# A change to a kernel

A Trainium2 kernel in Tile for eight cores. Each change is traced through the code before it is run; then its result is given, and at the end why.

## The reference

~~~python
import numpy as np
import jax
import jax.numpy as jnp
def _softmax(x, axis=-1):
    return jax.nn.softmax(x, axis=axis)
def _gelu(x):
    return jax.nn.gelu(x, approximate=True)
def _silu(x):
    return jax.nn.silu(x)
def _sigmoid(x):
    return jax.nn.sigmoid(x)
def _layernorm(x, axis=-1, eps=1e-05):
    m = jnp.mean(x, axis=axis, keepdims=True)
    v = jnp.var(x, axis=axis, keepdims=True)
    return (x - m) / jnp.sqrt(v + eps)
def _scatter_add(tgt, idx, src, axis=0):
    return tgt.at[idx].add(src)
def _segment_sum(src, seg, n):
    return jax.ops.segment_sum(src, seg, n)
kernel_name = 'mk_seq_postln_d1_jaxref_r4_cfb98f'
def setup_float32(seed: int=0):
    np.random.seed(seed)
    _w = jnp.asarray
    def _L0_attn_setup():
        import jax, jax.numpy as jnp
        import numpy as np
        B, T, C = (8, 512, 256)
        key = jax.random.key(0)
        ks = jax.random.split(key, 5)
        s_in = 1.0 / np.sqrt(C)
        s3 = 1.0 / np.sqrt(3 * C)
        return {'x': jax.random.normal(ks[0], (B, T, C), dtype=jnp.float32), 'w_attn': jax.random.normal(ks[1], (C, 3 * C), dtype=jnp.float32) * s_in, 'b_attn': jnp.zeros((3 * C,), dtype=jnp.float32), 'w_proj': jax.random.normal(ks[2], (C, C), dtype=jnp.float32) * s_in, 'b_proj': jnp.zeros((C,), dtype=jnp.float32)}
    _L0_attn_in = _L0_attn_setup()
    def _L0_ffn_setup():
        import jax, jax.numpy as jnp
        import numpy as np
        CAPACITY_RATIO = 0.75
        key = jax.random.key(0)
        k1, k2, k3 = jax.random.split(key, 3)
        B, L, D = (4, 2048, 256)
        x = jax.random.normal(k1, (B, L, D), dtype=jnp.float32)
        w_router = jax.random.normal(k2, (D,), dtype=jnp.float32) * 0.02
        w_block = jax.random.normal(k3, (D, D), dtype=jnp.float32) * 0.02
        return {'x': x, 'w_router': w_router, 'w_block': w_block}
    _L0_ffn_in = _L0_ffn_setup()
    _d = {'L0_attn_x': _L0_attn_in['x'], 'L0_attn_w_attn': _L0_attn_in['w_attn'], 'L0_attn_b_attn': _L0_attn_in['b_attn'], 'L0_attn_w_proj': _L0_attn_in['w_proj'], 'L0_attn_b_proj': _L0_attn_in['b_proj'], 'L0_ffn_w_router': _L0_ffn_in['w_router'], 'L0_ffn_w_block': _L0_ffn_in['w_block']}
    _x0 = _d['L0_attn_x']
    _d['L0_attn_x'] = jax.random.normal(jax.random.fold_in(jax.random.key(0), 1), (2, 4096, 256), dtype=_x0.dtype)
    del _x0
    return _d
def reference_float32(L0_attn_x, L0_attn_w_attn, L0_attn_b_attn, L0_attn_w_proj, L0_attn_b_proj, L0_ffn_w_router, L0_ffn_w_block):
    def _L0_attn_ref(x, w_attn, b_attn, w_proj, b_proj):
        import jax, jax.numpy as jnp
        import numpy as np
        B, T, C = (8, 512, 256)
        Bv, Tv, Cv = x.shape
        qkv = x @ w_attn + b_attn
        q, k, v = jnp.split(qkv, 3, axis=-1)
        mask = jnp.where(jnp.tril(jnp.ones((Tv, Tv), dtype=jnp.bool_)), 0.0, -10000000000.0)
        attn = jnp.einsum('btc,bsc->bts', q, k) / jnp.sqrt(jnp.float32(Cv)) + mask
        attn = jax.nn.softmax(attn, axis=-1)
        out = jnp.einsum('bts,bsc->btc', attn, v)
        return out @ w_proj + b_proj
    def _L0_ffn_ref(x, w_router, w_block):
        import jax, jax.numpy as jnp
        import numpy as np
        CAPACITY_RATIO = 0.75
        B, L, D = x.shape
        k = max(1, int(L * CAPACITY_RATIO))
        scores = jnp.einsum('bld,d->bl', x, w_router)
        _, top_idx = jax.lax.top_k(scores, k)
        selected = jnp.take_along_axis(x, top_idx[:, :, None], axis=1)
        processed = jax.nn.gelu(jnp.einsum('bkd,de->bke', selected, w_block))
        batch_idx = jnp.arange(B)[:, None]
        out = x.at[batch_idx, top_idx].set(processed)
        return out
    x = L0_attn_x
    x = _layernorm(x + _L0_attn_ref(x, L0_attn_w_attn, L0_attn_b_attn, L0_attn_w_proj, L0_attn_b_proj), axis=-1)
    x = _layernorm(x + _L0_ffn_ref(x, L0_ffn_w_router, L0_ffn_w_block), axis=-1)
    return x
_drawn_inputs = setup_float32
def setup_float32(seed=0):
    import zlib
    import numpy as np
    out = dict(_drawn_inputs(seed))
    spreads = {'L0_attn_b_attn': (0.0, 0.1), 'L0_attn_b_proj': (0.0, 0.1)}
    factors = {}
    for name, (base, spread) in spreads.items():
        noise = np.random.default_rng([zlib.crc32(name.encode()), seed]).standard_normal(out[name].shape)
        drawn = base * np.exp(spread * noise) if base else spread * noise
        out[name] = jnp.asarray(drawn.astype(out[name].dtype))
    for name, factor in factors.items():
        out[name] = (out[name] * factor).astype(out[name].dtype)
    return out
def setup_inputs():
    return {k: jnp.asarray(v).astype(jnp.bfloat16) for k, v in setup_float32(0).items()}
def reference(**inputs):
    out = reference_float32(**{k: v.astype(jnp.float32) for k, v in inputs.items()})
    return jax.tree.map(lambda v: v.astype(jnp.bfloat16), out)
~~~

## The kernel

This version passes the check below. Parts that the changes do not touch are left out, as marked.

~~~python
from concourse import mybir, bass
import concourse.tile as tile
from concourse.libnrt import PhysicalAddress, logical_to_physical_core_id
from concourse.kernels.custom_comms.operand import get_peer_info
F32 = mybir.dt.float32
BF = mybir.dt.bfloat16
I32 = mybir.dt.int32
A = mybir.AluOpType
AF = mybir.ActivationFunctionType
ET = mybir.EngineType
AX = mybir.AxisListType
GROUPS = [list(range(8))]
KSEL = 3072
EPS = 1e-5
VW = 260
GC = 0.044715
GK = 0.7978845608028654
SAFE = 55.0
def input_shard_spec():
    return {}
def _phys(arm, r):
    p = logical_to_physical_core_id(arm.logical - arm.logical % 8 + r, arm.node_id_4, trn_type="TRN2")
    return PhysicalAddress.from_phys(p, node_id=arm.node_id_4) if isinstance(p, int) else p
def kernel(tc, ins, outs):
    nc = tc.nc
    x = ins["L0_attn_x"]
    out = outs[0]
    w_attn, b_attn = ins["L0_attn_w_attn"], ins["L0_attn_b_attn"]
    w_proj, b_proj = ins["L0_attn_w_proj"], ins["L0_attn_b_proj"]
# ... lines 30 to 36 stand in the diff
            tc.psum_pool(name="psM", bufs=1) as psM, \
            tc.manual_schedule():
        pid = nc.sync.partition_id()
        wqk_in = cp.tile([128, 2, 512], BF, name="wqk_in")
        wv_in = cp.tile([128, 2, 256], BF, name="wv_in")
        wp = cp.tile([128, 2, 256], BF, name="wp")
        wblk = cp.tile([128, 2, 256], BF, name="wblk")
        bq = cp.tile([128, 2], BF, name="bq")
        bv = cp.tile([128, 2], BF, name="bv")
        bp = cp.tile([1, 256], BF, name="bp")
        wr = cp.tile([1, 256], BF, name="wr")
        xc = [cp.tile([128, 4, 256], BF, name=f"xc{b}") for b in range(2)]
        xo = [cp.tile([128, 4, 256], BF, name=f"xo{b}") for b in range(2)]
# ... lines 50 to 52 left out
        def ld(t, view):
            nc.sync.dma_start(out=t[:], in_=view[bass.ds(pid, 1)].rearrange("r p g c -> p (r g) c"))
        S.dma_start(out=wqk_in[:], in_=wa3[:, :, 0:512])
        ld(xc[0], xc_view[0])
        ld(xo[0], xo_view[0])
        S.dma_start(out=wv_in[:], in_=wa3[:, :, 512:768])
        nc.sync.dma_start(out=wp[:], in_=w_proj.rearrange("(h p) n -> p h n", p=128))
        ld(xc[1], xc_view[1])
        S.dma_start(out=bq[:], in_=b_attn[0:256].rearrange("(h p) -> p h", p=128))
        ld(xo[1], xo_view[1])
        nc.sync.dma_start(out=bv[:], in_=b_attn[512:768].rearrange("(h p) -> p h", p=128))
        nc.sync.dma_start(out=bp[:], in_=b_proj.rearrange("(o n) -> o n", o=1))
        nc.sync.dma_start(out=wr[:], in_=w_r.rearrange("(o n) -> o n", o=1))
        nc.sync.dma_start(out=wblk[:], in_=w_b.rearrange("(h p) n -> p h n", p=128))
        onesb = cp.tile([128, 128], BF, name="onesb")
        V.memset(onesb[:], 1.0)
        ident = cp.tile([128, 128], BF, name="ident")
        G.affine_select(ident[:], onesb[:], [[-1, 128]], A.is_equal, 0.0, base=0, channel_multiplier=1)
        ones32 = cp.tile([128, 128], F32, name="ones32")
        V.memset(ones32[:], 1.0)
        halfb = cp.tile([128, 1], BF, name="halfb")
        V.memset(halfb[:], 0.5)
        pidv = V.partition_id()
        rtab = cp.tile([128, 8], F32, name="rtab")
        G.iota(rtab[:], [[1, 8]], base=0, channel_multiplier=0, allow_small_or_imprecise_dtypes=True)
        rcol = cp.tile([128, 1], F32, name="rcol")
        V.tensor_copy(rcol[:], rtab[:, bass.ds(pidv, 1)])
        ident32 = cp.tile([128, 128], F32, name="ident32")
        G.affine_select(ident32[:], ones32[:], [[-1, 128]], A.is_equal, 0.0, base=0, channel_multiplier=1)
# ... lines 82 to 90 stand in the diff
        GT = [cp.tile([128, 2, 512], BF, name=f"GT{b}") for b in range(2)]
# ... lines 92 to 310 stand in the diff
        ffn_done = [0, 0]
        for b in range(2):
            G.memset(cnt[b][:], 0.0)
        npb = [0]
        def emit_S(grp):
            b, g, kind, gp = grp
            ps = psS.tile([128, 8, 128], F32, name="s")
            q0 = g * 128
# ... lines 319 to 346 stand in the diff
            if kind == "A":
                if part == 1:
# ... lines 349 to 367 stand in the diff
            V.scalar_tensor_tensor(h_[:], av[:, 0:256], rD[:, 0:1], xb[b][:, g, :], A.mult, A.add)
# ... lines 369 to 386 stand in the diff
            G.tensor_scalar(r2[:], rp[:, 0:1], 2.0, None, A.mult)
            yield
            x1b = wk.tile([128, 256], BF, name="x1b")
            S.activation(x1b[:], h_[:], AF.Identity, bias=nb[:, 0:1], scale=rp[:, 0:1])
            dg = wk.tile([128, 128], F32, name="dg")
            V.tensor_scalar(dg[:], ident32[:], sc[b][e][:, ei:ei + 1], None, A.mult)
            G.tensor_scalar(yu[b][g][:], h_[:], rp[:, 1:2], nb[:, 1:2], A.mult, A.add)
            yield
            pr = psM.tile([128, 128], F32, name="m")
            T.matmul(pr[:], ones32[:], dg[:], start=True, stop=True)
            S.copy(row[b][:, g * 128:(g + 1) * 128], pr[:])
            yield
            pt = psM.tile([128, 2, 128], BF, name="m")
            for h in range(2):
                T.transpose(pt[:, h, :], x1b[:, h * 128:(h + 1) * 128], ident[:])
            x1T = wk.tile([128, 2, 128], BF, name="x1T")
            V.tensor_copy(x1T[:], pt[:])
            yield
            u = psM.tile([128, 256], F32, name="u")
            for h in range(2):
                T.matmul(u[:], x1T[:, h, :], wblk[:, h, :], start=h == 0, stop=h == 1)
            sq = wk.tile([128, 256], F32, name="sq")
            S.activation(sq[:], u[:], AF.Square)
            V.scalar_tensor_tensor(sq[:], sq[:], 1.0 / GC, u[:], A.add, A.mult)
            yield
            th = sq
            S.activation(th[:], sq[:], AF.Tanh, scale=GK * GC)
            yield
            V.scalar_tensor_tensor(th[:], th[:], 1.0, u[:], A.add, A.mult)
            z = wk.tile([128, 256], F32, name="z")
            V.scalar_tensor_tensor(z[:], h_[:], r2[:, 0:1], th[:], A.mult, A.add)
            bs2 = wk.tile([128, 6], F32, name="bs2")
            mv2 = wk.tile([128, 2], F32, name="mv2")
            V.bn_stats(bs2[:], z[:])
            V.bn_aggr(mv2[:], bs2[:])
            rz = wk.tile([128, 1], F32, name="rz")
            nz = wk.tile([128, 1], F32, name="nz")
            G.tensor_scalar(rz[:], mv2[:, 1:2], 4.0 * EPS, None, A.add)
            G.tensor_tensor(rz[:], rz[:], mhalf[:, 0:1], A.pow)
            G.tensor_scalar(nz[:], rz[:], mv2[:, 0:1], -1.0, A.mult, A.mult)
            yield
            ys = z
# ... lines 429 to 486 stand in the diff
                cc.wait_inc(cc.sems[0], inc, acquire=[sx[b][e][:]])
# ... lines 488 to 496 stand in the diff
        def finish(b):
            for n in range(4):
                V.tensor_scalar(sel[b][:, n:n + 1], cnt[b][:, n:n + 1], KSEL - 0.25 - nhalf[b][n], None, A.is_lt)
            ov = out[b].rearrange("(g p r) c -> g p r c", g=4, p=128)
            with tc.collective(replica_groups=GROUPS, shared_outs=[t[:] for t in rb[b]], sems=4, stream=f"send{b}") as cc:
                for g in range(4):
                    V.scalar_tensor_tensor(rb[b][g][:, 0, :], dz[b][g][:], sel[b][:, g:g + 1], yu[b][g][:], A.mult, A.add)
                for arm in tc.SwitchCoreId([ET.Pool, ET.SP]):
                    me = arm.logical % 8
                    root = _phys(arm, 0)
                    if me:
                        p = get_peer_info(arm.pa, root)
                        for g in range(4):
                            cc.remote_dma(rb[b][g][:, me], rb[b][g][:, 0], remote_sem=cc.sems[g], pid=p.peer_pid,
                                          routing_id=p.peer_routing_id, dma_engine_mask=p.peer_dma_mask)
                    else:
                        n = sum(bin(get_peer_info(_phys(arm, r), root).peer_dma_mask).count("1") for r in range(1, 8))
                        cc.wait_entry_barrier(synchronizes=[t[:] for t in rb[b]])
                        for g in range(4):
                            cc.wait_inc(cc.sems[g], n, acquire=[rb[b][g][:]])
                            nc.sync.dma_start(out=ov[g], in_=rb[b][g][:])
            yield
        def advance():
            for gen in list(gens):
                try:
                    next(gen)
                except StopIteration:
                    gens.remove(gen)
        groups = []
        for b in range(2):
            for g in range(4):
                groups += [(b, g, "A", g), (b, g, "B", g)] + [(b, g, "F", gp) for gp in range(g)]
        pend = None
        def run_AV(pend, last):
            pg, pP = pend
            emit_AV(pg, pP, 0, last)
            if pg[2] == "F":
                advance()
            emit_AV(pg, pP, 1, last)
# ... lines 536 to 546 stand in the diff
            advance()
~~~

## The check

Each version is built for the chip and then run in the instruction-level simulator with its race detector on. The run must end, and the outputs must be finite and agree with the reference within bounds. A version can fail by a data race, a semaphore race, a deadlock, NaN or inf, wrong values, a read of memory that it has not written, or a refusal by the build. The simulator fills memory that was never written with NaN and refuses most reads of bytes that still belong to an earlier tile. Tile gives a tile its slot at its first write; tiles of one tag take their slots in the order in which the code first writes them, while other ready work may be reordered; a deadlock over slots is found when the kernel is built.

## Change 1, to the kernel above

~~~diff
--- before.py
+++ after.py
@@ -30,7 +30,7 @@
     w_r, w_b = ins["L0_ffn_w_router"], ins["L0_ffn_w_block"]
     V, S, G, T = nc.vector, nc.scalar, nc.gpsimd, nc.tensor
     with tc.sbuf_pool(name="const", bufs=1) as cp, \
-            tc.sbuf_pool(name="pp", bufs=3) as pp, \
+            tc.sbuf_pool(name="pp", bufs=3) as pp, tc.sbuf_pool(name="cmp", bufs=4) as cmp_, \
             tc.sbuf_pool(name="wk", bufs=2) as wk, tc.sbuf_pool(name="w1", bufs=1) as w1, \
             tc.psum_pool(name="psS", bufs=2) as psS, \
             tc.psum_pool(name="psA", bufs=2) as psA, \
@@ -82,9 +82,15 @@
         mhalf = cp.tile([128, 2], F32, name="mhalf")
         V.memset(mhalf[:], -0.5)
         PB = [cp.tile([128, 4, 128], BF, name=f"PB{i}") for i in range(2)]
-        xTx = [[cp.tile([128, 8, 256], BF, name=f"xTx{b}{g}") for g in range(4)] for b in range(2)]
-        Vx = [[cp.tile([128, 8, VW], BF, name=f"Vx{b}{g}") for g in range(4)] for b in range(2)]
-        nmall = cp.tile([128, 8, 2], F32, name="nmall")
+        mio = w1.tile([128, 4, 64], F32, name="big2")
+        G.iota(mio[:], [[-128, 4], [8, 64]], base=0, channel_multiplier=-1, allow_small_or_imprecise_dtypes=True)
+        riota = cp.tile([128, 128], F32, name="riota")
+        G.iota(riota[:], [[1, 128]], base=0, channel_multiplier=-8, allow_small_or_imprecise_dtypes=True)
+        gtab = cp.tile([128, 4], F32, name="gtab")
+        G.iota(gtab[:], [[1024, 4]], base=0, channel_multiplier=0, allow_small_or_imprecise_dtypes=True)
+        XT = [cp.tile([128, 4, 8, 256], BF, name=f"XT{b}") for b in range(2)]
+        VX = [cp.tile([128, 4, 8, VW], BF, name=f"VX{b}") for b in range(2)]
+        nmall = [cp.tile([128, 8, 1], F32, name=f"nmall{b}") for b in range(2)]
         vo = [cp.tile([128, 4, VW], BF, name=f"vo{b}") for b in range(2)]
         xcT = [cp.tile([128, 4, 2, 128], BF, name=f"xcT{b}") for b in range(2)]
         xoT = [cp.tile([128, 2, 512], BF, name=f"xoT{b}") for b in range(2)]
@@ -92,219 +98,252 @@
         xb = [cp.tile([128, 4, 256], F32, name=f"xb{b}") for b in range(2)]
         xn2 = cp.tile([128, 2, 4], F32, name="xn2")
         nm = cp.tile([128, 2], F32, name="nm")
-        ALL = [t[:] for b in range(2) for t in xTx[b] + Vx[b]] + [nmall[:]]
-        with tc.collective(replica_groups=GROUPS, shared_outs=ALL, sems=17) as cc:
-            sem_of = {}
-            incs = []
-            def bcast(k, dst, src):
-                inc = cc.remote_dma_broadcast_einops(dst[:], src, remote_sem=cc.sems[k], repeat="R p f -> S p R f")
-                incs.append((k, inc, dst))
+        def xT(b, g, j, h):
+            return XT[b][:, g, j, h * 128:(h + 1) * 128]
+        slots = {"m": psM, "u": psM, "s": psS, "av": psA}
+        def pt_(tag, shape, dt):
+            return slots[tag].tile(shape, dt, name=tag)
+        def evac(eng, o, i):
+            V.tensor_copy(o, i) if eng == "v" else S.copy(o, i)
+        def transp_c(b, gp, tag, eng):
+            ps = pt_(tag, [128, 2, 2, 128], BF)
+            for k in range(2):
+                for h in range(2):
+                    T.transpose(ps[:, k, h, :], xc[b][:, 2 * gp + k, h * 128:(h + 1) * 128], ident[:])
+            evac(eng, xcT[b][:, 2 * gp:2 * gp + 2], ps[:])
+        def transp_o(b, h, tag, eng):
+            ps = pt_(tag, [128, 512], BF)
+            for g in range(4):
+                T.transpose(ps[:, g * 128:(g + 1) * 128], xo[b][:, g, h * 128:(h + 1) * 128], ident[:])
+            evac(eng, xoT[b][:, h, :], ps[:])
+        def make_G(b, ch, tag, eng):
+            ps = pt_(tag, [128, 512], F32)
+            for h in range(2):
+                T.matmul(ps[:], wqk[:, h, ch * 128:(ch + 1) * 128], xoT[b][:, h, :], start=h == 0, stop=h == 1)
+            if eng == "v":
+                V.tensor_scalar(GT[b][:, ch, :], ps[:], gb[:, ch:ch + 1], None, A.add)
+            else:
+                S.activation(GT[b][:, ch, :], ps[:], AF.Identity, bias=gb[:, ch:ch + 1])
+        def make_V(b, g, tag, eng):
+            ps = pt_(tag, [128, 256], F32)
+            for h in range(2):
+                T.matmul(ps[:], xcT[b][:, g, h, :], wvp[:, h, :], start=h == 0, stop=h == 1)
+            evac(eng, vo[b][:, g, 0:256], ps[:])
+        def norms(b, engs):
+            for g in range(4):
+                if engs[g] == "v":
+                    junk = wk.tile([128, 256], BF, name="junk")
+                    V.scalar_tensor_tensor(junk[:], xc[b][:, g, :], 1.0, xc[b][:, g, :], A.mult, A.mult, accum_out=xn2[:, b, g:g + 1])
+                else:
+                    junk = wk.tile([128, 256], F32, name="sq")
+                    S.activation(junk[:], xc[b][:, g, :], AF.Square, accum_out=xn2[:, b, g:g + 1])
+            V.tensor_reduce(nm[:, b:b + 1], xn2[:, b, :], axis=AX.X, op=A.max)
+        def bcast(cc, k, dst, src):
+            inc = cc.remote_dma_broadcast_einops(dst, src, remote_sem=cc.sems[k], repeat="R p f -> S p R f")
+            return (k, inc, dst)
+        def send_xT(cc, k, b, g):
+            return bcast(cc, k, XT[b][:, g], xcT[b][:, g, :, :].rearrange("p h n -> p (h n)"))
+        def send_V(cc, k, b, g):
+            return bcast(cc, k, VX[b][:, g], vo[b][:, g, :])
+        def transpose_w(src, col0, tag, eng, name):
+            t = pp.tile([128, 2, 256], BF, name="P")
+            ps = pt_(tag, [128, 2, 256], BF)
+            for dh in range(2):
+                for ch in range(2):
+                    T.transpose(ps[:, dh, ch * 128:(ch + 1) * 128], src[:, ch, col0 + dh * 128: col0 + dh * 128 + 128], ident[:])
+            evac(eng, t[:], ps[:])
+            return t
+        def wprod(o, lT, r_, ch, tag, eng):
+            ps = pt_(tag, [128, 256], F32)
+            for dh in range(2):
+                T.matmul(ps[:], lT[:, dh, ch * 128:(ch + 1) * 128], r_[:, dh, :], start=dh == 0, stop=dh == 1)
+            evac(eng, o[:, ch, :], ps[:])
+        ALL = [XT[0][:], VX[0][:], XT[1][:, 0], VX[1][:, 0], nmall[0][:], nmall[1][:]]
+        mask = cp.tile([128, 4, 64], BF, name="mask")
+        with tc.collective(replica_groups=GROUPS, shared_outs=ALL, sems=9) as cc:
             warm = psM.tile([128, 512], F32, name="m")
-            for _ in range(14):
+            for _ in range(26):
                 T.matmul(warm[:, 0:128], onesb[:], onesb[:], start=True, stop=True)
             V.memset(vo[0][:, :, 256:VW], 1.0)
             V.memset(vo[1][:, :, 256:VW], 1.0)
-            def transp_c(b):
-                ps = psS.tile([128, 4, 2, 128], BF, name="s")
-                for g in range(4):
-                    for h in range(2):
-                        T.transpose(ps[:, g, h, :], xc[b][:, g, h * 128:(h + 1) * 128], ident[:])
-                V.tensor_copy(xcT[b][:, 0:2], ps[:, 0:2])
-                S.copy(xcT[b][:, 2:4], ps[:, 2:4])
-            def send_xT(b, g):
-                bcast(8 * b + g, xTx[b][g], xcT[b][:, g, :, :].rearrange("p h n -> p (h n)"))
-            def send_V(b, g):
-                bcast(8 * b + 4 + g, Vx[b][g], vo[b][:, g, :])
-            def norms(b):
-                for g in range(4):
-                    if g < 2:
-                        junk = wk.tile([128, 256], F32, name="junk")
-                        V.scalar_tensor_tensor(junk[:], xc[b][:, g, :], 1.0, xc[b][:, g, :], A.mult, A.mult, accum_out=xn2[:, b, g:g + 1])
-                    else:
-                        junk = wk.tile([128, 256], F32, name="sq")
-                        S.activation(junk[:], xc[b][:, g, :], AF.Square, accum_out=xn2[:, b, g:g + 1])
-            def transpose_w(src, col0, eng, tag):
-                t = cp.tile([128, 2, 256], BF, name=tag)
-                ps = psM.tile([128, 2, 256], BF, name="m" if eng == "v" else "u")
-                for dh in range(2):
-                    for ch in range(2):
-                        T.transpose(ps[:, dh, ch * 128:(ch + 1) * 128], src[:, ch, col0 + dh * 128: col0 + dh * 128 + 128], ident[:])
-                if eng == "v":
-                    V.tensor_copy(t[:], ps[:])
-                else:
-                    S.copy(t[:], ps[:])
-                return t
-            def transp_o(b):
-                ps = psS.tile([128, 2, 512], BF, name="s")
-                for h in range(2):
-                    for g in range(4):
-                        T.transpose(ps[:, h, g * 128:(g + 1) * 128], xo[b][:, g, h * 128:(h + 1) * 128], ident[:])
-                V.tensor_copy(xoT[b][:, 0, :], ps[:, 0, :])
-                S.copy(xoT[b][:, 1, :], ps[:, 1, :])
-            def make_G(b):
-                ps = psS.tile([128, 2, 512], F32, name="s")
-                for ch in range(2):
-                    for h in range(2):
-                        T.matmul(ps[:, ch, :], wqk[:, h, ch * 128:(ch + 1) * 128], xoT[b][:, h, :], start=h == 0, stop=h == 1)
-                V.tensor_scalar(GT[b][:, 0, :], ps[:, 0, :], gb[:, 0:1], None, A.add)
-                S.activation(GT[b][:, 1, :], ps[:, 1, :], AF.Identity, bias=gb[:, 1:2])
-            def make_V(b):
-                ps = psS.tile([128, 4, 256], F32, name="s")
-                for g in range(4):
-                    for h in range(2):
-                        T.matmul(ps[:, g, :], xcT[b][:, g, h, :], wvp[:, h, :], start=h == 0, stop=h == 1)
-                V.tensor_copy(vo[b][:, 0:2, 0:256], ps[:, 0:2])
-                S.copy(vo[b][:, 2:4, 0:256], ps[:, 2:4])
-            transp_c(0)
-            send_xT(0, 0)
-            send_xT(0, 1)
-            wqT = transpose_w(wqk_in, 0, "v", "wqT")
-            wkT = transpose_w(wqk_in, 256, "s", "wkT")
+            V.tensor_scalar(mask[:], mio[:], rcol[:, 0:1], 0.0, A.add, A.is_lt)
+            V.tensor_scalar(mask[:], mask[:], -30000.0, None, A.mult)
+            norms(0, "vvss")
+            wqT = transpose_w(wqk_in, 0, "m", "v", "wqT")
+            wkT = transpose_w(wqk_in, 256, "u", "s", "wkT")
+            transp_c(0, 0, "av", "v")
+            transp_c(0, 1, "av", "s")
+            incs = [bcast(cc, 8, nmall[0][:], nm[:, 0:1])]
+            incs.append(send_xT(cc, 0, 0, 0))
+            incs.append(send_xT(cc, 1, 0, 1))
             wqk = cp.tile([128, 2, 256], BF, name="wqk")
-            ps = psM.tile([128, 2, 256], F32, name="m")
-            for ch in range(2):
-                for dh in range(2):
-                    T.matmul(ps[:, ch, :], wqT[:, dh, ch * 128:(ch + 1) * 128], wkT[:, dh, :], start=dh == 0, stop=dh == 1)
-            V.tensor_copy(wqk[:, 0, :], ps[:, 0, :])
-            S.copy(wqk[:, 1, :], ps[:, 1, :])
+            wprod(wqk, wqT, wkT, 0, "m", "v")
+            wprod(wqk, wqT, wkT, 1, "u", "s")
+            wvT = transpose_w(wv_in, 0, "s", "v", "wvT")
             gb = cp.tile([128, 2], F32, name="gb")
-            ps = psM.tile([128, 2], F32, name="u")
+            ps = psS.tile([128, 2], F32, name="s")
             for ch in range(2):
                 for dh in range(2):
                     T.matmul(ps[:, ch:ch + 1], wkT[:, dh, ch * 128:(ch + 1) * 128], bq[:, dh:dh + 1], start=dh == 0, stop=dh == 1)
             V.tensor_copy(gb[:], ps[:])
-            transp_o(0)
-            wvT = transpose_w(wv_in, 0, "v", "wvT")
+            transp_o(0, 0, "av", "v")
+            transp_o(0, 1, "av", "s")
             wvp = cp.tile([128, 2, 256], BF, name="wvp")
-            ps = psM.tile([128, 2, 256], F32, name="u")
-            for ch in range(2):
-                for dh in range(2):
-                    T.matmul(ps[:, ch, :], wvT[:, dh, ch * 128:(ch + 1) * 128], wp[:, dh, :], start=dh == 0, stop=dh == 1)
-            V.tensor_copy(wvp[:, 0, :], ps[:, 0, :])
-            S.copy(wvp[:, 1, :], ps[:, 1, :])
-            make_G(0)
-            make_V(0)
-            send_V(0, 0)
-            send_xT(0, 2)
-            send_V(0, 1)
-            send_xT(0, 3)
-            send_V(0, 2)
-            send_V(0, 3)
-            norms(0)
-            norms(1)
-            V.tensor_reduce(nm[:], xn2[:], axis=AX.X, op=A.max)
-            incs.append((16, cc.remote_dma_broadcast_einops(nmall[:], nm[:], remote_sem=cc.sems[16], repeat="R p f -> S p R f"), nmall))
-            transp_c(1)
-            transp_o(1)
-            make_G(1)
-            make_V(1)
-            for g in range(4):
-                send_xT(1, g)
-                send_V(1, g)
-            for k, inc, dst in incs:
-                cc.wait_inc(cc.sems[k], inc, acquire=[dst[:]])
-        mio = w1.tile([128, 4, 64], F32, name="big2")
-        G.iota(mio[:], [[-128, 4], [8, 64]], base=0, channel_multiplier=-1, allow_small_or_imprecise_dtypes=True)
-        mask = cp.tile([128, 4, 64], BF, name="mask")
-        V.tensor_scalar(mask[:], mio[:], rcol[:, 0:1], 0.0, A.add, A.is_ge)
-        riota = cp.tile([128, 128], F32, name="riota")
-        G.iota(riota[:], [[1, 128]], base=0, channel_multiplier=-8, allow_small_or_imprecise_dtypes=True)
+            wprod(wvp, wvT, wp, 0, "m", "v")
+            wprod(wvp, wvT, wp, 1, "u", "s")
+            make_G(0, 0, "s", "v")
+            make_G(0, 1, "s", "s")
+            make_V(0, 0, "av", "v")
+            make_V(0, 1, "av", "s")
+            incs.append(send_V(cc, 4, 0, 0))
+            incs.append(send_V(cc, 5, 0, 1))
+            gm = cp.tile([1, 2], F32, name="gm")
+            def g_norm(b):
+                gsq = w1.tile([128, 2, 512], BF, name="big2")
+                V.tensor_tensor(gsq[:], GT[b][:], GT[b][:], A.mult)
+                ps = psM.tile([1, 512], F32, name="m")
+                for h in range(2):
+                    T.matmul(ps[:], onesb[:, 0:1], gsq[:, h, :], start=h == 0, stop=h == 1)
+                V.tensor_reduce(gm[:, b:b + 1], ps[:], axis=AX.X, op=A.max)
+            flags = [cp.tile([1, 1], I32, name=f"flag{b}") for b in range(2)]
+            def x_norm(b):
+                nx = wk.tile([128, 1], F32, name="nx")
+                V.tensor_reduce(nx[:], nmall[b][:, :, 0], axis=AX.X, op=A.max)
+                ps = psM.tile([1, 128], F32, name="u")
+                T.matmul(ps[:], nx[:], ident32[:], start=True, stop=True)
+                xm = wk.tile([1, 1], F32, name="xm")
+                V.tensor_reduce(xm[:], ps[:], axis=AX.X, op=A.max)
+                V.tensor_tensor(xm[:], xm[:], gm[:, b:b + 1], A.mult)
+                V.tensor_scalar(flags[b][:], xm[:], (SAFE * 16.0) ** 2, None, A.is_gt)
+            cc.wait_inc(cc.sems[8], incs[0][1], acquire=[nmall[0][:]])
+            g_norm(0)
+            make_V(0, 2, "av", "s")
+            make_V(0, 3, "av", "s")
+            incs.append(send_xT(cc, 2, 0, 2))
+            incs.append(send_V(cc, 6, 0, 2))
+            incs.append(send_xT(cc, 3, 0, 3))
+            incs.append(send_V(cc, 7, 0, 3))
+            x_norm(0)
+            for k, inc, dst in incs[1:]:
+                cc.wait_inc(cc.sems[k], inc, acquire=[dst])
         for t in PB:
             G.memset(t[:], 0.0)
-        ps = psM.tile([1, 256], F32, name="m")
-        for dh in range(2):
-            T.matmul(ps[:], bv[:, dh:dh + 1], wp[:, dh, :], start=dh == 0, stop=dh == 1)
-        bias1 = cp.tile([1, 256], F32, name="bias1")
-        V.tensor_tensor(bias1[:], ps[:], bp[:], A.add)
-        ps = psM.tile([128, 256], F32, name="u")
-        T.matmul(ps[:], ones32[0:1, :], bias1[:], start=True, stop=True)
         biasB = cp.tile([128, 256], F32, name="biasB")
-        S.copy(biasB[:], ps[:])
-        wsum = cp.tile([1, 1], F32, name="wsum")
-        wrc = cp.tile([1, 256], F32, name="wrc")
-        V.tensor_reduce(wsum[:], wr[:], axis=AX.X, op=A.add)
-        V.tensor_scalar(wsum[:], wsum[:], 1.0 / 256.0, None, A.mult)
-        V.tensor_scalar(wrc[:], wr[:], wsum[:, 0:1], None, A.subtract)
-        ps = psM.tile([128, 256], F32, name="m")
-        T.matmul(ps[:], ones32[0:1, :], wrc[:], start=True, stop=True)
         wrB = cp.tile([128, 256], F32, name="wrB")
-        S.copy(wrB[:], ps[:])
-        for b in range(2):
-            for g in range(4):
-                G.tensor_tensor(xb[b][:, g, :], xo[b][:, g, :], biasB[:], A.add)
-        gm = cp.tile([1, 2], F32, name="gm")
-        for b in range(2):
-            gsq = w1.tile([128, 2, 512], BF, name="big2")
-            V.tensor_tensor(gsq[:], GT[b][:], GT[b][:], A.mult)
-            ps = psM.tile([1, 512], F32, name="m")
-            for h in range(2):
-                T.matmul(ps[:], onesb[:, 0:1], gsq[:, h, :], start=h == 0, stop=h == 1)
-            V.tensor_reduce(gm[:, b:b + 1], ps[:], axis=AX.X, op=A.max)
-        nx = cp.tile([128, 2], F32, name="nx")
-        V.tensor_reduce(nx[:], nmall[:].rearrange("p r b -> p b r"), axis=AX.X, op=A.max)
-        ps = psM.tile([1, 2, 128], F32, name="u")
-        for b in range(2):
-            T.matmul(ps[:, b, :], nx[:, b:b + 1], ident32[:], start=True, stop=True)
-        xm = cp.tile([1, 2], F32, name="xm")
-        V.tensor_reduce(xm[:], ps[:], axis=AX.X, op=A.max)
-        V.tensor_tensor(xm[:], xm[:], gm[:], A.mult)
-        xm1 = cp.tile([1, 1], F32, name="xm1")
-        V.tensor_reduce(xm1[:], xm[:], axis=AX.X, op=A.max)
-        flag = cp.tile([1, 1], I32, name="flag")
-        V.tensor_scalar(flag[:], xm1[:], (SAFE * 16.0) ** 2, None, A.is_gt)
+        def rows():
+            ps = psM.tile([1, 256], F32, name="m")
+            for dh in range(2):
+                T.matmul(ps[:], bv[:, dh:dh + 1], wp[:, dh, :], start=dh == 0, stop=dh == 1)
+            bias1 = cp.tile([1, 256], F32, name="bias1")
+            V.tensor_tensor(bias1[:], ps[:], bp[:], A.add)
+            wsum = cp.tile([1, 1], F32, name="wsum")
+            wrc = cp.tile([1, 256], F32, name="wrc")
+            V.tensor_reduce(wsum[:], wr[:], axis=AX.X, op=A.add)
+            V.tensor_scalar(wsum[:], wsum[:], 1.0 / 256.0, None, A.mult)
+            V.tensor_scalar(wrc[:], wr[:], wsum[:, 0:1], None, A.subtract)
+            ps = psM.tile([128, 256], F32, name="u")
+            T.matmul(ps[:], ones32[0:1, :], bias1[:], start=True, stop=True)
+            S.copy(biasB[:], ps[:])
+            ps = psM.tile([128, 256], F32, name="m")
+            T.matmul(ps[:], ones32[0:1, :], wrc[:], start=True, stop=True)
+            S.copy(wrB[:], ps[:])
+            for b in range(2):
+                for g in range(4):
+                    G.tensor_tensor(xb[b][:, g, :], xo[b][:, g, :], biasB[:], A.add)
+        rows()
         def slow(b):
-            am = w1.tile([128, 8, 128], F32, name="big1")
+            ri3 = w1.tile([128, 8, 128], F32, name="big1")
             for R in range(8):
-                V.tensor_scalar(am[:, R, :], riota[:], rcol[:, 0:1], -128.0 * R, A.subtract, A.is_gt)
-                V.tensor_scalar(am[:, R, :], am[:, R, :], -1e30, None, A.mult)
-            def scores(g, gp):
-                ps = psS.tile([128, 8, 128], F32, name="s")
-                for hf in range(2):
-                    for h in range(2):
-                        T.matmul(ps[:, 4 * hf:4 * hf + 4, :], GT[b][:, h, g * 128:(g + 1) * 128],
-                                 xTx[b][gp][:, 4 * hf:4 * hf + 4, h * 128:(h + 1) * 128], start=h == 0, stop=h == 1)
-                if gp < g:
-                    return ps
-                sm = w1.tile([128, 8, 128], F32, name="big2")
-                V.tensor_tensor(sm[:], ps[:], am[:], A.add)
-                return sm
-            for g in range(4):
-                mx = wk.tile([128, 4], F32, name="mx")
-                for gp in range(g + 1):
-                    V.tensor_reduce(mx[:, gp:gp + 1], scores(g, gp)[:], axis=AX.XY, op=A.max)
-                nmx = wk.tile([128, 1], F32, name="nmx")
-                V.tensor_reduce(nmx[:], mx[:, 0:g + 1], axis=AX.X, op=A.max)
-                V.tensor_scalar(nmx[:], nmx[:], -1.0 / 16.0, None, A.mult)
-                av = psA.tile([128, 512], F32, name="av")
-                for gp in range(g + 1):
-                    sc_ = scores(g, gp)
+                V.tensor_scalar(ri3[:, R, :], riota[:], 128.0 * R, None, A.add)
+            with tc.For_i(0, 4) as g:
+                mo = wk.tile([128, 1], F32, name="mo")
+                acc = w1.tile([128, 257], F32, name="acc")
+                V.memset(mo[:], -1e30)
+                V.memset(acc[:], 0.0)
+                with tc.For_i(0, 4) as gp:
+                    thr = wk.tile([128, 1], F32, name="thr")
+                    V.tensor_tensor(thr[:], gtab[:, bass.ds(g, 1)], gtab[:, bass.ds(gp, 1)], A.subtract)
+                    V.tensor_tensor(thr[:], thr[:], rcol[:], A.add)
+                    am = w1.tile([128, 8, 128], F32, name="big2")
+                    V.tensor_scalar(am[:], ri3[:], thr[:, 0:1], -1e30, A.is_gt, A.mult)
+                    ps = psS.tile([128, 8, 128], F32, name="s")
+                    for hf in range(2):
+                        for h in range(2):
+                            T.matmul(ps[:, 4 * hf:4 * hf + 4, :], GT[b][:, h, bass.ds(g * 128, 128)],
+                                     XT[b][:, bass.ds(gp, 1), 4 * hf:4 * hf + 4, h * 128:(h + 1) * 128].rearrange("p o r n -> p (o r) n"),
+                                     start=h == 0, stop=h == 1)
+                    V.tensor_tensor(am[:], ps[:], am[:], A.add)
+                    mn = wk.tile([128, 1], F32, name="mn")
+                    V.tensor_reduce(mn[:], am[:], axis=AX.XY, op=A.max)
+                    V.tensor_tensor(mn[:], mn[:], mo[:], A.max)
+                    nmx = wk.tile([128, 1], F32, name="nmx")
+                    V.tensor_scalar(nmx[:], mn[:], -1.0 / 16.0, None, A.mult)
+                    al = wk.tile([128, 1], F32, name="al")
+                    S.activation(al[:], mo[:], AF.Exp, bias=nmx[:, 0:1], scale=1.0 / 16.0)
+                    V.tensor_copy(mo[:], mn[:])
                     Pr = pp.tile([128, 8, 128], BF, name="P")
-                    S.activation(Pr[:], sc_[:], AF.Exp, bias=nmx[:, 0:1], scale=1.0 / 16.0)
+                    S.activation(Pr[:], am[:], AF.Exp, bias=nmx[:, 0:1], scale=1.0 / 16.0)
                     pt = psM.tile([128, 8, 128], BF, name="m")
                     for R in range(8):
                         T.transpose(pt[:, R, :], Pr[:, R, :], ident[:])
                     Pk = pp.tile([128, 8, 128], BF, name="P")
                     V.tensor_copy(Pk[:], pt[:])
+                    av = psA.tile([128, 512], F32, name="av")
                     for R in range(8):
-                        T.matmul(av[:, 0:257], Pk[:, R, :], Vx[b][gp][:, R, 0:257], start=gp == 0 and R == 0,
-                                 stop=gp == g and R == 7, skip_group_check=True)
-                rD = wk.tile([128, 1], F32, name="rDs")
-                V.reciprocal(rD[:], av[:, 256:257])
-                V.scalar_tensor_tensor(xb[b][:, g, :], av[:, 0:256], rD[:, 0:1], xb[b][:, g, :], A.mult, A.add)
+                        T.matmul(av[:, 0:257], Pk[:, R, :], VX[b][:, bass.ds(gp, 1), R, 0:257].rearrange("p o n -> p (o n)"),
+                                 start=R == 0, stop=R == 7, skip_group_check=True)
+                    V.scalar_tensor_tensor(acc[:], acc[:], al[:, 0:1], av[:, 0:257], A.mult, A.add)
+                rs_ = wk.tile([128, 1], F32, name="rDs")
+                V.reciprocal(rs_[:], acc[:, 256:257])
+                xbg = xb[b][:, bass.ds(g, 1), :].rearrange("p o n -> p (o n)")
+                V.scalar_tensor_tensor(xbg, acc[:, 0:256], rs_[:, 0:1], xbg, A.mult, A.add)
             V.memset(GT[b][:], 0.0)
+            V.memset(VX[b][:].rearrange("p g r n -> p (g r) n")[:, :, 0:256], 0.0)
+        def guard(b):
+            fv = nc.values_load(flags[b][0:1, 0:1], min_val=0, max_val=1)
+            with tc.If(fv > 0):
+                slow(b)
+        def prep1():
+            norms(1, "vvss")
+            transp_c(1, 0, "m", "v")
+            yield
+            transp_c(1, 1, "u", "s")
+            transp_o(1, 0, "m", "v")
+            yield
+            transp_o(1, 1, "u", "s")
+            yield
+            make_G(1, 0, "m", "v")
+            make_G(1, 1, "u", "s")
+            yield
+            make_V(1, 0, "m", "v")
+            make_V(1, 1, "u", "s")
+            yield
+            make_V(1, 2, "m", "v")
+            make_V(1, 3, "u", "s")
+            yield
+            g_norm(1)
+            yield
             for g in range(4):
-                V.memset(Vx[b][g][:, :, 0:256], 0.0)
-        fv = nc.values_load(flag[0:1, 0:1], min_val=0, max_val=1, engines=[ET.PE, ET.Activation, ET.DVE])
-        with tc.If(fv > 0):
-            slow(0)
-            slow(1)
+                while g and group_no[0] < 5 + 2 * g:
+                    yield
+                outs_ = [XT[1][:, g], VX[1][:, g]] + ([nmall[1][:]] if g == 0 else [])
+                with tc.collective(replica_groups=GROUPS, shared_outs=outs_, sems=3) as cc:
+                    inc = [send_xT(cc, 0, 1, g), send_V(cc, 1, 1, g)]
+                    if g == 0:
+                        inc.append(bcast(cc, 2, nmall[1][:], nm[:, 1:2]))
+                    for k, n_, dst in inc:
+                        cc.wait_inc(cc.sems[k], n_, acquire=[dst])
+                yield
+            x_norm(1)
+        group_no = [0]
         rb = [[cp.tile([128, 8, 256], BF, name=f"rb{b}{g}") for g in range(4)] for b in range(2)]
         hh = [[cp.tile([128, 256], F32, name=f"hh{b}{g}") for g in range(4)] for b in range(2)]
         yu = [[cp.tile([128, 256], F32, name=f"yu{b}{g}") for g in range(4)] for b in range(2)]
         dz = hh
         row = [cp.tile([128, 512], F32, name=f"row{b}") for b in range(2)]
-        sc = [[cp.tile([128, 2], F32, name=f"sc{b}0"), cp.tile([128, 1], F32, name=f"sc{b}1"), cp.tile([128, 1], F32, name=f"sc{b}2")] for b in range(2)]
-        sx = [[cp.tile([128, 8, 2], F32, name=f"sx{b}0"), cp.tile([128, 8, 1], F32, name=f"sx{b}1"), cp.tile([128, 8, 1], F32, name=f"sx{b}2")] for b in range(2)]
+        NSET = [(4,), (3, 1)]
+        sc = [[cp.tile([128, n], F32, name=f"sc{b}{k}") for k, n in enumerate(NSET[b])] for b in range(2)]
+        sx = [[cp.tile([128, 8, n], F32, name=f"sx{b}{k}") for k, n in enumerate(NSET[b])] for b in range(2)]
         cnt = [cp.tile([128, 4], F32, name=f"cnt{b}") for b in range(2)]
         sel = [cp.tile([128, 4], F32, name=f"sel{b}") for b in range(2)]
         nact = [0, 0]
@@ -319,28 +358,25 @@
             if kind == "F":
                 for j in range(8):
                     for h in range(2):
-                        T.matmul(ps[:, j, :], xTx[b][gp][:, j, h * 128:(h + 1) * 128], GT[b][:, h, q0:q0 + 128], start=h == 0, stop=h == 1)
+                        T.matmul(ps[:, j, :], xT(b, gp, j, h), GT[b][:, h, q0:q0 + 128], start=h == 0, stop=h == 1)
                 P = pp.tile([128, 8, 128], BF, name="P")
                 S.activation(P[:], ps[:], AF.Exp, scale=1.0 / 16.0)
             elif kind == "A":
                 for j in range(4):
                     for h in range(2):
-                        T.matmul(ps[:, j, :], xTx[b][g][:, j, h * 128:(h + 1) * 128], GT[b][:, h, q0:q0 + 128], start=h == 0, stop=h == 1)
+                        T.matmul(ps[:, j, :], xT(b, g, j, h), GT[b][:, h, q0:q0 + 128], start=h == 0, stop=h == 1)
+                T.matmul(ps[:, 0:4, 0:64], ident[:], mask[:], start=False, stop=True, skip_group_check=True)
                 P = pp.tile([128, 4, 128], BF, name="PA")
                 S.activation(P[:], ps[:, 0:4, :], AF.Exp, scale=1.0 / 16.0)
             else:
                 for j in range(4):
                     for h in range(2):
-                        T.matmul(ps[:, j, 0:64], xTx[b][g][:, 4 + j, h * 128:(h + 1) * 128], GT[b][:, h, q0 + 64:q0 + 128], start=h == 0, stop=h == 1)
+                        T.matmul(ps[:, j, 0:64], xT(b, g, 4 + j, h), GT[b][:, h, q0 + 64:q0 + 128], start=h == 0, stop=h == 1)
+                T.matmul(ps[:, 0:4, 0:64], ident[:], mask[:], start=False, stop=True, skip_group_check=True)
                 P = PB[npb[0] % 2]
                 npb[0] += 1
                 S.activation(P[:, :, 64:128], ps[:, 0:4, 0:64], AF.Exp, scale=1.0 / 16.0)
             return P
-        def emit_mask(grp, P):
-            if grp[2] == "A":
-                V.tensor_tensor(P[:, :, 0:64], P[:, :, 0:64], mask[:], A.mult)
-            elif grp[2] == "B":
-                V.tensor_tensor(P[:, :, 64:128], P[:, :, 64:128], mask[:], A.mult)
         avt = {}
         def emit_AV(grp, P, part, last):
             b, g, kind, gp = grp
@@ -349,19 +385,19 @@
                     return
                 avt[b, g] = psA.tile([128, 512], F32, name="av")
                 for j in range(4):
-                    T.matmul(avt[b, g][:, 0:257], P[:, j, :], Vx[b][g][:, j, 0:257], start=j == 0, stop=False, skip_group_check=True)
+                    T.matmul(avt[b, g][:, 0:257], P[:, j, :], VX[b][:, g, j, 0:257], start=j == 0, stop=False, skip_group_check=True)
             elif kind == "B":
                 if part == 1:
                     return
                 for j in range(4):
-                    T.matmul(avt[b, g][:, 0:257], P[:, j, :], Vx[b][g][:, 4 + j, 0:257], start=False, stop=last and j == 3, skip_group_check=True)
+                    T.matmul(avt[b, g][:, 0:257], P[:, j, :], VX[b][:, g, 4 + j, 0:257], start=False, stop=last and j == 3, skip_group_check=True)
             else:
                 for j in range(4 * part, 4 * part + 4):
-                    T.matmul(avt[b, g][:, 0:257], P[:, j, :], Vx[b][gp][:, j, 0:257], start=False, stop=last and j == 7, skip_group_check=True)
+                    T.matmul(avt[b, g][:, 0:257], P[:, j, :], VX[b][:, gp, j, 0:257], start=False, stop=last and j == 7, skip_group_check=True)
         gens = []
         def post(b, g):
             av = avt[b, g]
-            e, ei = (0, g) if g < 2 else (g - 1, 0)
+            e, ei = (1, 0) if (b, g) == (1, 3) else (0, g)
             rD = wk.tile([128, 1], F32, name="rD")
             V.reciprocal(rD[:], av[:, 256:257])
             h_ = hh[b][g]
@@ -369,18 +405,18 @@
             bs = wk.tile([128, 6], F32, name="bs")
             mv = wk.tile([128, 2], F32, name="mv")
             V.bn_stats(bs[:], h_[:])
+            junk = wk.tile([128, 256], BF, name="junk")
+            dot = wk.tile([128, 1], F32, name="dot")
+            V.scalar_tensor_tensor(junk[:], h_[:], 1.0, wrB[:], A.mult, A.mult, accum_out=dot[:])
             V.bn_aggr(mv[:], bs[:])
             vv = wk.tile([128, 2], F32, name="vv")
             V.tensor_scalar(vv[:, 0:1], mv[:, 1:2], EPS, None, A.add)
             V.tensor_scalar(vv[:, 1:2], mv[:, 1:2], (4.0 + EPS) / 4.0, EPS * EPS / 4.0, A.mult, A.add)
-            junk = wk.tile([128, 256], F32, name="junk")
-            dot = wk.tile([128, 1], F32, name="dot")
-            V.scalar_tensor_tensor(junk[:], h_[:], 1.0, wrB[:], A.mult, A.mult, accum_out=dot[:])
             rp = wk.tile([128, 2], F32, name="rp")
             nb = wk.tile([128, 2], F32, name="nb")
             G.tensor_tensor(rp[:], vv[:], mhalf[:], A.pow)
             G.tensor_tensor(sc[b][e][:, ei:ei + 1], dot[:], rp[:, 0:1], A.mult)
-            if g >= 1:
+            if ei == NSET[b][e] - 1:
                 gens.append(exch(b, e))
             G.tensor_scalar(nb[:], rp[:], mv[:, 0:1], -1.0, A.mult, A.mult)
             r2 = wk.tile([128, 1], F32, name="r2")
@@ -429,58 +465,42 @@
             S.activation(ys[:], z[:], AF.Identity, bias=nz[:, 0:1], scale=rz[:, 0:1])
             G.tensor_tensor(dz[b][g][:], ys[:], yu[b][g][:], A.subtract)
             ffn_done[b] += 1
-        def col(b, R, g):
-            return sx[b][0][:, R, g:g + 1] if g < 2 else sx[b][g - 1][:, R, 0:1]
-        def count(b, cms, lo, hi):
-            n0, n1 = lo // 128, hi // 128
+        def count(b, cms):
             pc = psM.tile([128, 4], F32, name="m")
+            n0, n1 = min(c[2] for c in cms), max(c[3] for c in cms)
             for n in range(n0, n1):
-                for i, (cm, w) in enumerate(cms):
-                    T.matmul(pc[:, n:n + 1], cm[:, (n - n0) * 128:(n - n0 + 1) * 128], w[:, 0:1], start=i == 0, stop=i == len(cms) - 1)
+                mine = [c for c in cms if c[2] <= n < c[3]]
+                for i, (cm, w, lo, hi) in enumerate(mine):
+                    T.matmul(pc[:, n:n + 1], cm[:, (n - lo) * 128:(n - lo + 1) * 128], w[:, 0:1], start=i == 0, stop=i == len(mine) - 1)
             V.tensor_tensor(cnt[b][:, n0:n1], cnt[b][:, n0:n1], pc[:, n0:n1], A.add)
-        def cmp_old(b, e):
-            g = e + 1
-            for k in range(e):
-                n = 2 if k == 0 else 1
-                cm = w1.tile([128, 8 * n, 128], BF, name=f"big{n}")
-                sxf = sx[b][k][:].rearrange("p r n -> p (r n)")
-                eng = V
-                eng.tensor_tensor(cm[:], row[b][:, g * 128:(g + 1) * 128].unsqueeze(1).to_broadcast([128, 8 * n, 128]),
-                                  sxf.unsqueeze(2).to_broadcast([128, 8 * n, 128]), A.is_lt)
-                yield
-                count(b, [(cm[:, i, :], onesb) for i in range(8 * n)], g * 128, (g + 1) * 128)
-        def cmp_new(b, e, per):
-            gs = (0, 1) if e == 0 else (e + 1,)
-            hi = 128 * (e + 2)
-            cols = [col(b, R, g) for g in gs for R in range(8)]
-            pend = None
+        nhalf = [[0.0] * 4, [0.0] * 4]
+        def compare(b, cols, lo, hi, per):
+            pend = [None, None]
             i = 0
-            while cols or pend:
+            w = (hi - lo) * 128
+            cols = list(cols)
+            while cols or any(pend):
                 nxt = []
+                done = pend.pop(0)
+                if done:
+                    count(b, done)
                 for eng in per[i % len(per)]:
                     if not cols:
                         break
-                    s = cols.pop()
-                    cm = pp.tile([128, 512], BF, name="cm" + eng)
-                    if eng == "v":
-                        V.tensor_scalar(cm[:, 0:hi], row[b][:, 0:hi], s, None, A.is_lt)
-                        nxt.append((cm, onesb))
-                    elif eng == "g":
-                        G.tensor_scalar(cm[:, 0:hi], row[b][:, 0:hi], s, None, A.is_lt)
-                        nxt.append((cm, onesb))
+                    s = cols.pop(0)
+                    cm = cmp_.tile([128, 512], BF, name="cm" + eng)
+                    src = row[b][:, lo * 128:hi * 128]
+                    if eng == "s":
+                        S.activation(cm[:, 0:w], src, AF.Sign, bias=s, scale=-1.0)
+                        nxt.append((cm, halfb, lo, hi))
+                        for n in range(lo, hi):
+                            nhalf[b][n] += 64.0
                     else:
-                        S.activation(cm[:, 0:hi], row[b][:, 0:hi], AF.Sign, bias=s, scale=-1.0)
-                        nxt.append((cm, halfb))
-                        for n in range(hi // 128):
-                            nhalf[b][n] += 64.0
-                if pend:
-                    count(b, pend, 0, hi)
-                pend = nxt
+                        (V if eng == "v" else G).tensor_scalar(cm[:, 0:w], src, s, None, A.is_lt)
+                        nxt.append((cm, onesb, lo, hi))
+                pend.append(nxt)
                 i += 1
                 yield
-        nhalf = [[0.0] * 4, [0.0] * 4]
-        old_done = {}
-        new_done = {}
         def exch(b, e):
             with tc.collective(replica_groups=GROUPS, shared_outs=[sx[b][e][:]], sems=1) as cc:
                 inc = cc.remote_dma_broadcast_einops(sx[b][e][:], sc[b][e][:], remote_sem=cc.sems[0], repeat="R p f -> S p R f")
@@ -488,9 +508,16 @@
             yield
             yield
             yield
-            yield from cmp_old(b, e)
-            yield from cmp_new(b, e, [["v", "g", "v"], ["v", "s", "v"]])
-            if e == 2:
+            def cols(k):
+                return [sx[b][k][:, R, n:n + 1] for n in range(NSET[b][k]) for R in range(8)]
+            if b == 0:
+                yield from compare(0, cols(0), 0, 4, ["vvs", "vvg"])
+            elif e == 0:
+                yield from compare(1, cols(0), 0, 3, ["vvs", "vvg"])
+            else:
+                yield from compare(1, cols(0), 3, 4, ["vvs"])
+                yield from compare(1, cols(1), 0, 4, ["vvs"])
+            if e == len(NSET[b]) - 1:
                 while ffn_done[b] < 4:
                     yield
                 yield from finish(b)
@@ -536,11 +563,16 @@
             if last:
                 gens.append(post(pg[0], pg[1]))
             advance()
-        for grp in groups:
+        gens.append(prep1())
+        for k, grp in enumerate(groups):
+            group_no[0] = k
+            if k == 0:
+                guard(0)
+            elif grp == (1, 0, "A", 0):
+                guard(1)
             P = emit_S(grp)
             if pend is not None:
                 run_AV(pend, grp[:2] != pend[0][:2])
-            emit_mask(grp, P)
             pend = (grp, P)
         run_AV(pend, True)
         while gens:
~~~

### Trace

1. The hunks in order.
 - Hunk 1 adds pool `cmp_` with 4 buffers.
 - Hunk 2 moves `mio`, `riota` and `gtab` up, merges `xTx`/`Vx` into `XT`/`VX`, and splits `nmall` per batch.
 - Hunk 3 rewrites the prologue: one collective with 9 semaphores for batch 0, a generator `prep1` for batch 1, and a per-batch `guard`. `slow` becomes dynamic loops, and the mask becomes additive (0 or -30000).
 - Hunk 4 drops `emit_mask` and adds to kinds A and B a matmul of `ident` and `mask` into `ps[:, 0:4, 0:64]` with `start=False`. It also re-indexes `VX`.
 - Hunk 5 regroups the score exchange by `NSET`.
 - Hunk 6 rewrites counting as `compare` with a two-deep `pend`.
 - Hunk 7 changes the order of compare calls.
 - Hunk 8 starts `prep1`, sets `group_no`, and calls the guards at k=0 and at (1,0,"A",0).

2. Is the collective bookkeeping complete in the prologue? Semaphore 8 carries `nmall[0]`, 0 to 3 carry xT, and 4 to 7 carry V. Each is used once. `incs[0]` is waited for separately before `x_norm(0)`, and `incs[1:]` holds the other eight. Nine semaphores match `sems=9`. Destinations `XT[0]` and `VX[0]` are in `ALL`. Nothing is shared between two increments.

3. Is batch 1 ready before `guard(1)`? Batch 0 has 2+3+4+5 = 14 groups, so `guard(1)` runs at k=14, before that trip's `run_AV`. Advances run once for each A or B and twice for each F, giving 18 by the end of k=13.
 - `prep1` spends seven advances up to `g_norm(1)`.
 - The eighth, at k=7, sends g=0. The ninth, at k=8, passes the test 8 ≥ 7 and sends g=1.
 - g=2 needs group 9 and goes at the eleventh advance. g=3 needs group 11 and goes at the fourteenth.
 - `x_norm(1)` runs at the fifteenth, at k=12.
So all of `XT[1]`, `VX[1]`, `nmall[1]` and `flags[1]` are written in code before k=14. `group_no` is assigned before `prep1` first runs.

4. Can `cmp_` slots be exhausted? `compare` pops and counts the step two back before it allocates. With "vvs" two `cmv` tiles come per step, so the live set is two from the previous step plus two new ones, exactly 4.
 - Batch 0 has 32 columns, three a step: steps 0 to 10 allocate, and step 12 counts the last.
 - Taking the first advance after the one that queues `exch(0,0)` as number 1, compare step 0 is advance 4 and step 12 is advance 16.
 - `post(1,2)` joins at advance 12, so `exch(1,0)` compares from advance 16. It runs later in the list than batch 0's generator, which has by then emitted its last count.
 - `exch(1,0)` has 24 columns and allocates until advance 23. `exch(1,1)` starts allocating at 24, with two `cmv` tiles of the last trip still live: 2+2 = 4.
An extra hidden yield shifts every exchange alike. No slot cycle follows.

5. Does the count cover every pair? In batch 0 it is 32 columns against rows 0 to 4. In batch 1 it is set 0 against blocks 0 to 3, then set 0 against block 3, then set 1 against blocks 0 to 4. That covers all four groups against all columns. A Sign column contributes half of ±1, and `nhalf` adds 64 per column (128 partitions times one half). `finish` subtracts it, so the offset agrees.

6. PSUM space: psS has 2 tiles of 4 KiB, which is 4 banks. psA has 2 banks and psM has "m" and "u". The total is 8, as before. The new prologue tiles fit their tags: `[128,512]` in F32 is one bank. On SBUF, `cmp_` holds three tags of four 1 KiB tiles, 12 KiB, against 9 KiB before in `pp`. The weight transposes move to tag "P". Growth is small and the remainder cannot be totalled.

7. Weight transposes now share "P" in `pp` with 3 slots: `wqT`, `wkT`, `wvT`. The fourth tile of that tag is a later P, whose release needs only the readers in `wprod` and `gb`, all emitted earlier. This closes.

8. Are the mask values right? `mio` is -128j + 8n - p, and adding the rank gives query minus key. `A.is_lt` yields 1 where the key is later, times -30000. After the scale of 1/16 the exponent is about -1875, and exp gives 0. Both `ident` and `mask` are bf16 in SBUF, and the output is 256 columns within one bank. The intent and the operands are legal.

9. Does the mask matmul really add to the scores? The code for kind A is `T.matmul(ps[:, j, :], ..., start=h == 0, ...)` for j=0..3, then `T.matmul(ps[:, 0:4, 0:64], ident[:], mask[:], start=False, ...)`. `ps[:, 0:4, :]` is 4 × 128 × 4 bytes = 2048 bytes, exactly one bank. The Trainium skill (PSUM) states that a first matmul of a group clears the written bits over the whole 2 KiB bank on the quadrants written, and that a matmul without the flag overwrites where the bit is clear.
 - j=0, h=0: the bits of the bank clear, and columns 0 to 127 are set. h=1 adds.
 - j=1, h=0: the bank clears again, including columns 0 to 127, whose data stays. Columns 128 to 255 are set.
 - j=2 clears likewise.
 - j=3, h=0: the bank clears, and only columns 384 to 511 are set.
 - Mask matmul: for j=3 it adds. For j=0, 1, 2 the bits of columns 0 to 63 of each block are clear, so it overwrites the scores with 0 or -30000.

10. Does anything set those bits again? Between j=3 and the mask matmul no other write reaches the bank; the second half of `ps`, `ps[:, 4:8]`, is another bank. TensorE matmuls complete in program order, so the sequence is fixed. Before the change the same per-j starts were harmless, because each group of two matmuls closed before the next start and the mask was applied by VectorE on P.

11. Kind B is the same: `ps[:, j, 0:64]` for j=0..3 lies in the same bank, with a start for each j, then the same mask matmul. Scores for j=0..2 are lost there as well.

12. How large is the effect? Unmasked entries of three of the four key blocks get score 0, hence weight 1 instead of exp(score). The denominator in column 256 changes with them. Everything stays finite. The early queries, in group 0, rely on these diagonal blocks alone, so their attention becomes nearly uniform over most keys. The altered rows also feed the router dot product and the selection of 3072 rows. A row whose selection flips takes a different feed-forward path.

13. `slow` runs only if the bound is exceeded; its `av` groups start per gp in one tile and its operands have dynamic slices. No fault is met there on the usual path.

14. Weighing: the semaphores, slot counts and batch 1 ordering close on printed lines. The mask matmul's overwrite is certain on every schedule under the written-bits rule, raises no error and yields finite numbers. The forecast is wrong values. The remaining doubt is whether the disturbed attention stays within the bounds, or whether the simulator clears the bits over less than a bank.

Verdict before the run: it gives wrong values (chance of passing: 24 in 100).

### Result

The version gave wrong values.

~~~text
AssertionError: relative error 4.800960e-02 > 2e-2
assert 0.04800959979231019 < 0.02
~~~

## Trying a fix

Steps 9 to 11 found it: each `start=h == 0` clears the bank's written bits, so the added mask matmul overwrites scores of `j` 0 to 2. Relative error 4.800960e-02 exceeds 2e-2. Only the bank's first matmul may start, in kinds A and B; `skip_group_check=True` allows the rest.

~~~diff
--- before.py
+++ after.py
@@ -365,5 +365,5 @@
                 for j in range(4):
                     for h in range(2):
-                        T.matmul(ps[:, j, :], xT(b, g, j, h), GT[b][:, h, q0:q0 + 128], start=h == 0, stop=h == 1)
+                        T.matmul(ps[:, j, :], xT(b, g, j, h), GT[b][:, h, q0:q0 + 128], start=j == 0 and h == 0, stop=h == 1, skip_group_check=True)
                 T.matmul(ps[:, 0:4, 0:64], ident[:], mask[:], start=False, stop=True, skip_group_check=True)
                 P = pp.tile([128, 4, 128], BF, name="PA")
@@ -372,5 +372,5 @@
                 for j in range(4):
                     for h in range(2):
-                        T.matmul(ps[:, j, 0:64], xT(b, g, 4 + j, h), GT[b][:, h, q0 + 64:q0 + 128], start=h == 0, stop=h == 1)
+                        T.matmul(ps[:, j, 0:64], xT(b, g, 4 + j, h), GT[b][:, h, q0 + 64:q0 + 128], start=j == 0 and h == 0, stop=h == 1, skip_group_check=True)
                 T.matmul(ps[:, 0:4, 0:64], ident[:], mask[:], start=False, stop=True, skip_group_check=True)
                 P = PB[npb[0] % 2]
~~~

One clear per bank remains. For `j` above 0, `h` 0 finds clear bits and overwrites, `h` 1 adds, and the mask matmul then adds to all four blocks; columns 64 to 127 of kind A keep plain sums. No tile, slot or semaphore changes. The remaining risk is a second numerical fault hidden by the first, or a group rule that the flag does not lift. Both look less likely than a pass. Chance of passing: 86 in 100.

The patched version passed the check.

The pass confirms the forecast: with one clear per bank, the sums and the masks accumulate in kinds A and B, and no second fault shows. The patch cures the fault and gives up nothing of the change. No run tested the two edits apart, nor whether `skip_group_check=True` is needed on them; the patched version was not run on a chip. Kind F has no matmul across its blocks, so its starts may stay.

## Why change 1 failed

The deciding rule, from the Trainium skill (PSUM), is that a starting matmul clears written bits over its whole bank on the quadrants it writes, and a later matmul without a start adds only where a bit is set.

The passing kernel had the same starts, but nothing accumulated across blocks afterwards: `emit_mask` multiplied P on VectorE. The rule was measured on trn2, so a chip would return wrong numbers too (not run).

The trace in hindsight. Step 9 decided it, with step 10 ruling out any later write to the bank.

Step 1 miscounts: "Hunk 8 starts `prep1`" is the ninth hunk, and "It also re-indexes `VX`" is the fifth. Its labels six to eight are one low, while its label five fits the new `e, ei` line (`NSET` itself is set in the third hunk, and its test before `exch` is in the sixth). It also says that `gtab` is moved up, but the diff only adds it: `gtab` is new.

Step 12, "their attention becomes nearly uniform over most keys", is too wide for group 0. The mask matmul covers only columns 0 to 63 of kind A, so queries 64 to 127 keep all four kind A blocks exact and lose three of their eight blocks.

Step 3's 18 advances and step 4's four live `cmv` tiles recount correctly. Step 6 left the SBUF total open; the run reached comparison, so the build had space. The failing run settles step 14's doubt about the bounds, and the pass of the patched version shows that the score starts carried the error past them.

To carry over. When a mask or bias moves into PSUM as a `start=False` matmul over several blocks, replay the written bits start by start: a later block's start in the same bank and quadrants clears the earlier blocks' bits, so the last matmul overwrites them instead of adding.
